# A change to a kernel

A Trainium2 kernel in raw Bass. Each change is traced through the code before it is run; then its result is given, and at the end why.

## The inputs

From the reference program:

~~~python
kernel_name = 'mk_prb_d1_jaxref_r8_d39e0a'
_drawn_inputs = setup_inputs
def setup_inputs(seed: int=0):
    np.random.seed(seed)
    _w = jnp.asarray
    def _L0_attn_setup():
        import jax, jax.numpy as jnp
        import numpy as np
        NUM_BUCKETS = 63
        def _rp_bucket(N):
            rel = jnp.arange(N)[None, :] - jnp.arange(N)[:, None]
            half = NUM_BUCKETS // 2
            return (jnp.clip(rel, -half, half) + half).astype(jnp.int32)
        key = jax.random.key(seed)
        ks = jax.random.split(key, 7)
        B, N, C, H = (4, 128, 128, 16)
        hd = C // H
        g = lambda k, shp, sc: jax.random.normal(k, shp, jnp.float32) * sc
        return {'x': g(ks[0], (B, N, C), 1.0), 'w_qkv': g(ks[1], (3 * C, C), C ** (-0.5)), 'w_proj': g(ks[2], (C, C), C ** (-0.5)), 'b_proj': jnp.zeros((C,), jnp.float32), 'rpe_q_table': g(ks[3], (H, hd, NUM_BUCKETS), 0.02), 'rpe_k_table': g(ks[4], (H, hd, NUM_BUCKETS), 0.02), 'rpe_v_table': g(ks[5], (H, NUM_BUCKETS, hd), 0.02)}
    _L0_attn_in = _L0_attn_setup()
    def _L0_ffn_setup():
        import jax, jax.numpy as jnp
        import numpy as np
        E = 64
        K = 6
        CAP = 64
        ROUTE_SCALE = 1.0
        key = jax.random.key(seed)
        ks = jax.random.split(key, 9)
        B, S, D, I = (2, 128, 128, 88)
        SI = 2 * I
        s = 0.02
        return {'x': jax.random.normal(ks[0], (B, S, D), jnp.float32), 'gate_w': jax.random.normal(ks[1], (E, D), jnp.float32) * s, 'gate_b': jnp.zeros((E,), jnp.float32), 'w1': jax.random.normal(ks[2], (E, I, D), jnp.float32) * s, 'w2': jax.random.normal(ks[3], (E, D, I), jnp.float32) * s, 'w3': jax.random.normal(ks[4], (E, I, D), jnp.float32) * s, 'ws1': jax.random.normal(ks[5], (SI, D), jnp.float32) * s, 'ws2': jax.random.normal(ks[6], (D, SI), jnp.float32) * s, 'ws3': jax.random.normal(ks[7], (SI, D), jnp.float32) * s}
    _L0_ffn_in = _L0_ffn_setup()
    _d = {'L0_attn_x': _L0_attn_in['x'], 'L0_attn_w_qkv': _L0_attn_in['w_qkv'], 'L0_attn_w_proj': _L0_attn_in['w_proj'], 'L0_attn_b_proj': _L0_attn_in['b_proj'], 'L0_attn_rpe_q_table': _L0_attn_in['rpe_q_table'], 'L0_attn_rpe_k_table': _L0_attn_in['rpe_k_table'], 'L0_attn_rpe_v_table': _L0_attn_in['rpe_v_table'], 'L0_ffn_gate_w': _L0_ffn_in['gate_w'], 'L0_ffn_gate_b': _L0_ffn_in['gate_b'], 'L0_ffn_w1': _L0_ffn_in['w1'], 'L0_ffn_w2': _L0_ffn_in['w2'], 'L0_ffn_w3': _L0_ffn_in['w3'], 'L0_ffn_ws1': _L0_ffn_in['ws1'], 'L0_ffn_ws2': _L0_ffn_in['ws2'], 'L0_ffn_ws3': _L0_ffn_in['ws3']}
    _x0 = _d['L0_attn_x']
    _d['L0_attn_x'] = jax.random.normal(jax.random.fold_in(jax.random.key(seed), 1), (4, 1024, 128), dtype=_x0.dtype)
    del _x0
    return _d
def setup_inputs(seed=0):
    import zlib
    import numpy as np
    out = dict(_drawn_inputs(seed))
    spreads = {'L0_attn_b_proj': (0.0, 0.367), 'L0_ffn_gate_b': (0.0, 0.8)}
    factors = {'L0_attn_rpe_q_table': 39.96,
     'L0_attn_rpe_k_table': 64.0,
     'L0_attn_rpe_v_table': 16.493,
     'L0_ffn_gate_w': 8.0,
     'L0_ffn_w1': 8.0,
     'L0_ffn_w2': 8.0,
     'L0_ffn_w3': 8.0,
     'L0_ffn_ws1': 8.0,
     'L0_ffn_ws2': 8.0,
     'L0_ffn_ws3': 8.0}
    for name, (base, spread) in spreads.items():
        noise = np.random.default_rng([zlib.crc32(name.encode()), seed]).standard_normal(out[name].shape)
        drawn = base * np.exp(spread * noise) if base else spread * noise
        out[name] = jnp.asarray(drawn.astype(out[name].dtype))
    for name, factor in factors.items():
        out[name] = (out[name] * factor).astype(out[name].dtype)
    return out
~~~

## The kernel

This version passes the check below. Parts that the changes do not touch are left out, as marked.

~~~python
import concourse.bass as bass
from concourse import mybir
from contextlib import ExitStack
class Sig:
    def __init__(self, sem):
        self.sem = sem
        self.n = 0
class Line:
    def __init__(self):
        self.q = []
        self.seen = {}
    def do(self, f, sig=None, by=1):
        if sig is None:
            self.q.append(f)
            return None
        sig.n += by
        self.q.append(lambda e: f(e).then_inc(sig.sem, by))
        return sig, sig.n
    def dma(self, sig, out, in_):
        return self.do(lambda e: e.dma_start(out, in_), sig, 16)
    def wait(self, sig, n=None):
        n = sig.n if n is None else n
        if n and n > self.seen.get(id(sig), 0):
            self.seen[id(sig)] = n
            self.q.append(lambda e: e.wait_ge(sig.sem, n))
    def after(self, *tokens):
        for t in tokens:
            if t is not None:
                self.wait(*t)
    def emit(self, e):
        for f in self.q:
            f(e)
class Area:
    def __init__(self, arena, start, cols):
        self.arena, self.at, self.end = arena, start, start + cols
    def carve(self, cols, dt=mybir.dt.float32):
        n = (cols + 1) // 2 if dt is mybir.dt.bfloat16 else cols
        n = (n + 7) // 8 * 8
        v = self.arena[:, self.at:self.at + n]
        self.at += n
        assert self.at <= self.end, (self.at, self.end)
        return (v if dt is mybir.dt.float32 else v.bitcast(dt))[:, 0:cols]
    def area(self, cols):
        a = Area(self.arena, self.at, cols)
        self.at += cols
        assert self.at <= self.end, (self.at, self.end)
        return a
def fused_block(nc, x, w_qkvT, w_qk, w_projT, b_proj, rk, rq, rv, rvL, rvR, gate_wT, gate_b,
# ... lines 49 to 52 left out
    ALU = mybir.AluOpType
    ACT = mybir.ActivationFunctionType
    AX = mybir.AxisListType
    T, NB, H, B = 4096, 32, 16, 4
    NU = B * H
    NT_ = 8 * NU
    LAG = 12
    MOE_AT = (16, 19, 25, 28, 29, 2)
    MOE_FROM = 170
    XNC, NVO = 5, 2
    BANDS, NR = (5, 8, 11, 14), 2
    C0, C1, X0, L1 = 2, 4, -7, 1
    R0, P0, DISP = 2, 20, 34
    TD = (2, 1, 2, 1, 1, 1, 1, 1, 1, 0, 0, 2)
    DW0, DW2 = 4, (6, 8, 10)
    SCALE = 8.0 ** -0.5
    EPS = 1e-5
    NEG = -3.0e38
    KA, KB = 99, 102
    def scratch(name, shape, dt):
        return nc.dram_tensor(name, shape, dt, kind="Internal").ap()
# ... lines 74 to 88 left out
    TX = T + 64
# ... lines 90 to 94 left out
    with ctx:
        def sig(name):
            return Sig(ctx.enter_context(nc.semaphore(name)))
        arena = ctx.enter_context(nc.sbuf_tensor("arena", [128, 51 * 1024], fp32))
        psum = ctx.enter_context(nc.psum_tensor("psum", [128, 4096], fp32))
        bank = lambda i: psum[:, 512 * i:512 * i + 512]
        psB, psA = psum[:, 0:1024], [bank(2), bank(3), bank(4)]
        PE, ACTL, DVE, POOL, SP = Line(), Line(), Line(), Line(), Line()
# ... lines 103 to 110 left out
        ident = carve(128)
# ... lines 112 to 119 left out
        NM = carve(24, bf16)
        NT = carve(128, bf16)
# ... lines 122 to 124 left out
        TK = [carve(3 * 128, bf16).rearrange("p (a n) -> p a n", a=3) for _ in range(2)]
        TQ = carve(128, bf16)
# ... lines 127 to 130 left out
        KLR = [aKLR.carve(2048, bf16).rearrange("p (a n) -> p a n", a=2) for _ in range(3)]
        OTl = Area(arena, keep_at + 1024, 1024).carve(1024)
        QS = [aKLR.carve(T, bf16), None]
        K0 = [aKLR.carve(T + 64, bf16), None]
        NSL = 24
        aDS = whole.area(3072 + NSL * 288 + 96)
        DS = aDS.carve(3072)
        DWb = aDS.carve(NSL * 288 + 96)
        VB = [carve(2 * NB * 9).rearrange("p (a n c) -> p a n c", a=2, c=9) for _ in range(2)]
        aP = whole.area(3072)
        P = [aP.carve(1024) for _ in range(3)]
        aWB = whole.area(32 * 192)
        WB = [aWB.carve(32 * 192).rearrange("p (n c) -> p n c", c=192), None]
# ... lines 144 to 150 left out
        TT = [aR3.carve(192 * 8).rearrange("p (u d) -> p u d", d=8) for _ in range(2)]
        OTs = aR3.carve(1024)
        NG = 16
        moe_at = aR3.at
        XG = [aR3.carve(256).rearrange("p (a c) -> p a c", a=2) for _ in range(2)]
        XB = aR3.carve(256)
        W13 = [aR3.carve(704) for _ in range(2)]
        W2 = [aR3.carve(512).rearrange("p (e n) -> p e n", e=4) for _ in range(2)]
        EX = aR3.carve(256)
        HG = aR3.carve(256)
        YO = [aR3.carve(256).rearrange("p (a n) -> p a n", a=2) for _ in range(2)]
# ... lines 162 to 166 left out
        aR3.at = aR3.end - 128
        RC = aR3.carve(128).rearrange("p (b n) -> p b n", b=4)
        def again(a, cols):
            start = a.end - cols
            return Area(arena, start, cols)
        XT = again(aR1, 4128).carve(T)
        r2 = again(aR2, 6144)
        X = r2.carve(T).rearrange("p (n c) -> p n c", c=128)
        r0 = again(aWB, 6144)
        HT = [a.carve(1024).rearrange("p (a n) -> p a n", a=2) for a in (r2, r0)]
# ... lines 177 to 182 left out
        XN = r3.carve(T).rearrange("p (n c) -> p n c", c=128)
# ... lines 184 to 189 left out
        WF = r3.carve(64).rearrange("p (a n) -> p a n", a=2)
        FAB = r3.carve(64).rearrange("p (a n) -> p a n", a=2)
# ... lines 192 to 196 left out
        LG = r3.carve(2048).rearrange("p (n c) -> p n c", c=64)
        VS = again(aDS, T).carve(T).rearrange("p (h n d) -> p h n d", h=H, d=8)
        rp = again(aWB, 6144)
        PC = [[rp.carve(3 * n, bf16).rearrange("p (a n) -> p a n", a=3) for n in (512, 512, 256)] for _ in range(3)]
# ... lines 201 to 207 left out
        SC = q3.carve(2048).rearrange("p (n c) -> p n c", c=64)
        SB = q3.carve(NB * 66).rearrange("p (n c) -> p n c", c=66)
        RB = q3.carve(NB * 66).rearrange("p (n c) -> p n c", c=66)
        Mk = q3.carve(2048, bf16).rearrange("p (n c) -> p n c", c=64)
        Cp = q3.carve(2048, bf16).rearrange("p (n c) -> p n c", c=64)
        Z = SB.rearrange("p n c -> p (n c)")[:, 0:2048].rearrange("p (n c) -> p n c", c=64)
        KP = RB.rearrange("p n c -> p (n c)")[:, 0:2048].rearrange("p (n c) -> p n c", c=64)
# ... lines 215 to 232 left out
        def stats_of(*tiles):
            DVE.wait(dX[tiles[0] // 4])
            for n in tiles:
                t = dve(lambda e, n=n: e.bn_stats(out=stats[:, n, :], in_=X[:, n, :]))
            DVE.after(t)
            for n in tiles:
                ev["mv", n // 4] = dve(lambda e, n=n: e.bn_aggr(out=mv[:, n, :], in_=stats[:, n, :]))
        def deviation(c):
            ACTL.after(ev["mv", c], tEps)
            ev["sd", c] = act(lambda e: e.activation(rstd[:, 4 * c:4 * c + 4], mv[:, 4 * c:4 * c + 4, 1], ACT.Sqrt, bias=eps))
        def norm(*tiles):
            c = tiles[0] // 4
            if tiles[0] % 4 == 0:
                DVE.after(ev["sd", c])
                ev["rs", c] = dve(lambda e: e.reciprocal(rstd[:, 4 * c:4 * c + 4], rstd[:, 4 * c:4 * c + 4]))
            DVE.after(ev["rs", c])
            for n in tiles:
                ev["xn", c] = dve(lambda e, n=n: e.tensor_scalar(XN[:, n, :], X[:, n, :], mv[:, n, 0:1], rstd[:, n:n + 1],
                                                                 op0=ALU.subtract, op1=ALU.mult))
        def transposes(c):
            PE.after(tIdent, tPs, ev["xn", c], ev.get(("xt", c - 1)))
            for i in range(4):
                t = pe(lambda e, i=i: e.transpose(bank(0)[:, 128 * i:128 * i + 128], XN[:, 4 * c + i, :], ident))
            ev["tr", c] = t
        def transposed(c):
            ACTL.after(ev["tr", c])
            ev["xt", c] = act(lambda e: e.activation(XT[:, 512 * c:512 * c + 512], bank(0), ACT.Copy))
        bank_of = lambda k: bank((1, 2, 3, 4, 6)[k % 5])[:, 0:256 if k % 3 == 2 else 512]
        def product(k):
            c, t = divmod(k, 3)
            PE.after(ev["xt", c], ev.get(("r", k - 5)))
            o = bank_of(k)
            if t < 2:
                ev["pr", k] = pe(lambda e: e.matmul(o, wqkv[:, 128 * t:128 * t + 128], XT[:, 512 * c:512 * c + 512],
                                                    start=True, stop=True))
                return
            PE.after(ev["wf"])
            for a in range(2):
                for i in range(2):
                    ev["pr", k] = pe(lambda e, a=a, i=i: e.matmul(
                        o[64 * i + 32 * a:64 * i + 32 * a + 32, :], WF[:, a, :],
                        XT[:, 512 * c + 256 * i:512 * c + 256 * i + 256], start=True, stop=True, skip_group_check=True))
        def values(c):
            for i in range(2):
                PE.after(ev.get(("v", c - 1, i)), ev["wf"])
                for k in range(2):
                    n = 4 * c + 2 * i + k
                    t = pe(lambda e, n=n, i=i, k=k: e.matmul(bank(5 + 2 * i)[:, 192 * k:192 * k + 192],
                                                             XT[:, 128 * n:128 * n + 128], wqkv[:, 256:448],
                                                             start=True, stop=True, skip_group_check=True))
                ev["pv", c, i] = t
        def values_out(c, i):
            o = bank(5 + 2 * i)[:, 0:384].rearrange("p (n c) -> p n c", c=192)
            n = slice(4 * c + 2 * i, 4 * c + 2 * i + 2)
            ACTL.after(ev["pv", c, i])
            ev["vs"] = t = act(lambda e: e.activation(VS[:, :, n, :].rearrange("p h n d -> p n h d"),
                                                      o[:, :, 0:128].rearrange("p n (h d) -> p n h d", h=16), ACT.Copy))
            DVE.after(t)
            ev["v", c, i] = dve(lambda e: e.tensor_copy(LG[:, n, :], o[:, :, 128:192]))
        def first_piece(k):
            c, t = divmod(k, 3)
            n = 256 if t == 2 else 512
            ACTL.after(ev["pr", k])
            if c >= 3:
                ACTL.wait(dPc[c % 3], 64 * (c // 3))
            p = act(lambda e: e.activation(PC[c % 3][t][:, 0, :], bank_of(k), ACT.Copy))
            DVE.after(p, ev.get(("p3", k - 3)))
            ev["r", k] = dve(lambda e: e.tensor_tensor(Rs[:, t, 0:n], bank_of(k), PC[c % 3][t][:, 0, :], ALU.subtract))
        def other_pieces(k):
            c, t = divmod(k, 3)
            n = 256 if t == 2 else 512
            ACTL.after(ev["r", k])
            p = act(lambda e: e.activation(PC[c % 3][t][:, 1, :], Rs[:, t, 0:n], ACT.Copy))
            POOL.after(p)
            ev["p3", k] = pool(lambda e: e.tensor_tensor(PC[c % 3][t][:, 2, :], Rs[:, t, 0:n], PC[c % 3][t][:, 1, :], ALU.subtract))
            SP.after(ev["p3", k])
            if t < 2:
                SP.dma(dPc[c % 3], (QPd, KPd)[t][:, :, 512 * c:512 * c + 512], PC[c % 3][t])
                return
            for i in range(2):
                SP.dma(dPc[c % 3], FUd[:, :, 512 * c + 256 * i:512 * c + 256 * i + 256], PC[c % 3][t][64 * i:64 * i + 64])
        def pieces_out():
            return [(g, g.n) for g in dPc]
        def constant_rows(b):
            four = lambda v, lo, hi: v[lo:hi, :].unsqueeze(1).to_broadcast([hi - lo, 4, 1024])
            SP.dma(dC, QS[b][48:99, :].rearrange("p (r n) -> p r n", r=4), four(cst[0], 48, 99))
            SP.dma(dC, K0[b][48:102, 32:32 + T].rearrange("p (r n) -> p r n", r=4), four(cst[1], 48, 102))
            ev["const", b] = SP.dma(dC, TK[b][48:96, :, 0:127],
                                    cst[4, 48:96, 384:768].rearrange("p (a n) -> p a n", a=3)[:, :, 0:127])
        def operand_edges(b):
            POOL.after(ev.get("xtused") if b else None)
            pool(lambda e: e.memset(K0[b][:, 0:32], 0.0))
            ev["edge", b] = pool(lambda e: e.memset(K0[b][:, 32 + T:64 + T], 0.0))
        spare = [(bank(5 + i), sig(f"spare{i}_taken")) for i in range(3)]
        order = [0, 1, 2]
        def next_spare(keep=False):
            i = order.pop(0)
            if not keep:
                order.append(i)
            o, free = spare[i]
            PE.wait(free)
            return (i, o, free) if keep else (o, free)
        def spares_taken():
            return [(g, g.n) for _, g in spare]
        sB, sA, sAfree = sig("pe_scoresT"), sig("pe_scores"), sig("scores_read")
        sP, sPV, sWB = sig("p_ready"), sig("pe_pv"), sig("window_ready")
        sNM = sig("neg_max")
        dPV = [sig(f"dma_pv{i}") for i in range(2)]
        dM = [sig(f"dma_m{i}") for i in range(2)]
        dQS = [sig(f"dma_qs{i}") for i in range(2)]
        dK0 = [sig(f"dma_k0{i}") for i in range(2)]
        dTQ, dVs, dFX = sig("dma_tq"), sig("dma_vs"), sig("dma_far")
        dTK = [sig(f"dma_tk{i}") for i in range(2)]
        dTT = [sig(f"dma_tt{i}") for i in range(2)]
        dKLR = [sig(f"dma_klr{i}") for i in range(3)]
        dDW = [sig(f"dma_dw{i}") for i in range(3)]
        dDWo, dOT = sig("dma_dw_out"), sig("dma_ot_out")
        def rows_of(d, h, first, reps, step, c):
            return bass.AP(tensor=d.tensor, offset=(8 * h * 3 + first) * T + c.start,
                           ap=[[step * T, reps], [3 * T, 8], [1, c.stop - c.start]])
        def far_rows(h, a):
            return FUd[32 * a + 2 * h:32 * a + 2 * h + 2].rearrange("r a n -> (r a) n")
        def group(v, g):
            return v.rearrange("r (n g s) -> r g n s", g=4, s=32)[:, g]
        def clear_far(i):
            v = FXd.rearrange("g r a n -> (g r a n)").rearrange("(i k n) -> i k n", i=8, k=8)[i]
            ev["clear"] = SP.dma(dFX, v, cst[4, 0:48, :].rearrange("r n -> (r n)").unsqueeze(0).to_broadcast([8, 48 * 1024]))
        def expand_far(g):
            SP.after(ev["clear"], *pieces_out())
            ev["FX"] = SP.dma(dFX, group(FXd[g].rearrange("r a n -> (r a) n"), g), group(FUd.rearrange("r a n -> (r a) n"), g))
        def load_far(h, a, sg, o, c):
            if h == 0:
                for g in range(4):
                    t = SP.dma(sg, group(o[6 * g:6 * g + 6, :], g), group(far_rows(h, a)[:, c], g))
                return t
            SP.after(ev["FX"])
            return SP.dma(sg, o, FXd[:, 32 * a + 2 * h:32 * a + 2 * h + 2, :, c].rearrange("g r a n -> g (r a) n"))
        def load_q(h):
            b, c = h % 2, slice(0, T)
            SP.after(ev.get(("TQx", h - 1)))
            ev["TQ", h] = SP.dma(dTQ, TQ[0:48, 0:127], TQd[h])
            SP.after(ev.get(("B", 32 * (h - 1) - 1)), ev.get(("A", 32 * (h - 1) - 1)))
            for r, first, reps in ((0, 0, 3), (3, 1, 2), (5, 2, 1)):
                SP.dma(dQS[b], QS[b][8 * r:8 * r + 8 * reps, :], rows_of(QPd, h, first, reps, 0, c))
            SP.after(ev["const", b])
            ev["Q", h] = load_far(h, 0, dQS[b], QS[b][48:72, :], c)
        def load_k(h):
            b, c = h % 2, slice(0, T)
            k = slice(32, 32 + T)
            ev["TK", h] = SP.dma(dTK[b], TK[b][0:48, :, 0:127], TKd[h].unsqueeze(1).to_broadcast([48, 3, 127]))
            for r, first, reps in ((0, 0, 3), (3, 0, 2), (5, 0, 1)):
                SP.dma(dK0[b], K0[b][8 * r:8 * r + 8 * reps, k], rows_of(KPd, h, first, reps, 1, c))
            ev["K", h] = load_far(h, 1, dK0[b], K0[b][72:96, k], c)
        def load_head(h):
            load_q(h)
            load_k(h)
        def load_values(h):
            SP.after(ev.get(("VB", h - 1)), ev["vout"])
            ev["Vs", h] = SP.dma(dVs, Vs, Vd[h])
        def add_clipped(h, *sides):
            b = h % 2
            DVE.after(ev["Vs", h], ev.get(("PV", 32 * (h - 1) - 1)), ev["ones", b])
            for a in sides:
                ev["VB", h] = dve(lambda e, a=a: e.tensor_tensor(
                    VB[b][:, a, :, 0:8], Vs.rearrange("p (n d) -> p n d", d=8),
                    tvl[:, a, 8 * h:8 * h + 8].unsqueeze(1).to_broadcast([128, NB, 8]), ALU.add))
        def load_tables(h):
            b = h % 2
            SP.after(ev.get(("OTAB", h - 2)), ev["bands"], ev["routed"])
            for t, lo, n, w in ((T0d, 0, 128, 255), (TLd, 128, 32, 159), (TRd, 160, 32, 159)):
                src = bass.AP(tensor=t.tensor, offset=h * w * 8, ap=[[8, 128], [1, 8 * n]])
                ev["TT", h] = SP.dma(dTT[b], TT[b][:, lo:lo + n, :].rearrange("p u d -> p (u d)"), src)
        def load_klr(u):
            h, b = divmod(u, 4)
            s, k0 = u % 3, K0[h % 2]
            SP.after(ev.get(("B", 8 * (u - 2) - 1)), ev.get(("A", 8 * (u - 2) - 1)), ev["K", h])
            c = slice(32 + 1024 * b, 32 + 1024 * b + 1024)
            SP.dma(dKLR[s], KLR[s][0:48, :, :], k0[0:48, c].unsqueeze(1).to_broadcast([48, 2, 1024]))
            ev["KLR", u] = SP.dma(dKLR[s], KLR[s][96:99, :, :], FUd[32 + 2 * h:34 + 2 * h, :, 1024 * b:1024 * b + 1024].rearrange("r a n -> a r n"))
        def load_dw(u):
            h, b = divmod(u, 4)
            s = u % 3
            SP.after(ev.get(("B", 8 * (u - 2) - 1)), ev.get(("Af", 16 * (u - 2) - 1)), ev["DWo", h], ev["zero", s])
            for g in range(4):
                v = DWb[32 * g:32 * g + 32, 8 * s * 288:(8 * s + 8) * 288].rearrange("p (n c) -> p n c", c=288)
                src = DWd[h].rearrange("(b n g) (s c) -> b g s n c", b=4, n=8, s=32)[b, g]
                ev["DW", u] = SP.dma(dDW[s], v[:, :, 96 + 32 * g:192 + 32 * g], src)
        def dw_expand(h):
            DVE.after(ev["TQ", h], ev.get(("DWq", h - 1)))
            p = TQ[0:48, 0:96].ap
            src = bass.AP(tensor=TQ.tensor, offset=TQ.offset, ap=[list(p[0])[:1] + [48], [1, 32], [1, 96]])
            ev["TQx", h] = dve(lambda e: e.tensor_copy(TQx[0:48, :, :], src))
        def dw_q(h, s0, ns):
            b = h % 2
            PE.after(ev["Q", h], ev["TQx", h], ev["const", b])
            o, free = next_spare()
            for i in range(ns):
                s = s0 + i
                t = pe(lambda e, i=i, s=s: e.matmul(o[:, 96 * i:96 * i + 96], QS[b][0:72, s:s + 4065:32], TQx[0:72, 31 - s, :],
                                                    start=True, stop=True, skip_group_check=True))
            ev["DWq", h] = t
            ACTL.after(t, ev.get(("DWo", h - 1)))
            ACTL.do(lambda e: e.activation(DS[:, 96 * s0:96 * (s0 + ns)], o[:, 0:96 * ns], ACT.Copy), free)
            ev["DWqs", h] = spares_taken()
        def dw_k(h, k):
            b = h % 2
            PE.after(ev["K", h], ev["TK", h])
            o, free = next_spare()
            for i in range(16):
                c = 16 * k + i - 32
                a = 0 if c < 0 else 1 if c < 32 else 2
                t = pe(lambda e, i=i, a=a, c=c: e.matmul(
                    o[:, 32 * i:32 * i + 32], K0[b][0:96, 32 + c:32 + c + 4065:32], TK[b][0:96, a, 63 - c:95 - c],
                    start=True, stop=True, skip_group_check=True))
            DVE.after(t, *ev["DWqs", h])
            v = DS.rearrange("p (s c) -> p s c", c=96)[:, :, 16 * k:16 * k + 16]
# ... lines 449 to 452 left out
        def dw_tasks(h):
            out, s0 = [], 0
            for ns in (5, 5, 5, 5, 4, 4, 4):
                out.append(lambda s0=s0, ns=ns: dw_q(h, s0, ns))
                s0 += ns
            return out + [lambda i=i: dw_k(h, i) for i in range(6)]
        def otab(h, c, b0=0, b1=4):
# ... lines 460 to 464 left out
            W = WB[b]
            w4 = W.rearrange("p (b n) c -> p b n c", b=4)
            for kk in range(2):
                k = 2 * c + kk
                for part in range(2):
                    if part == 1 and not (k < 2 or k > 5):
                        continue
                    for tau in range(4):
# ... lines 473 to 489 left out
                        st = first[tau]
                        first[tau] = False
                        last = kk == 1 and tau == 3 and (part == 1 or 2 <= k <= 5)
                        t = pe(lambda e, o=o, lhs=lhs, rhs=rhs, st=st, last=last: e.matmul(
                            o, lhs, rhs, start=st, stop=last, skip_group_check=True))
            ev["OTAB", h] = t
            ACTL.after(t, ev.get(("OTd", h if b0 else h - 1)) if b0 or h + 1 < H else None, ev.get("routed"))
            s = OTs if h + 1 < H else OTl
            ACTL.after(ev.get(("OTl", h)))
# ... lines 499 to 501 left out
            if c == 3:
                SP.after(*spares_taken())
                ev["OTd", h] = SP.dma(dOT, OTd[:, h] if b0 == 0 else OLd[:, 0], s)
        def parts(ib, half):
            lo, hi = 512 * half, 512 * half + 512
            w0, w1 = max(0, 128 * ib - 32), min(1024, 128 * ib + 160)
            cut = ((False, 0, w0), (True, w0, w1), (False, w1, 1024))
            return [(w, max(a, lo), min(z, hi)) for w, a, z in cut if max(a, lo) < min(z, hi)]
        def a_half(n, half):
            u, ib = divmod(n, 8)
            h, b = divmod(u, 4)
            hb, s = h % 2, u % 3
            t = 2 * n + half
            ps = psA[t % 3]
            lo, hi = 512 * half, 512 * half + 512
            PE.after(ev["Q", h], ev["K", h], ev["KLR", u], ev["const", hb], ev.get(("Af", t - 3)))
            lhs = QS[hb][0:KA, 1024 * b + 128 * ib:1024 * b + 128 * ib + 128]
            ops = []
            for kind, a, z in (("L", 0, 128 * ib), ("0", 128 * ib, 128 * ib + 128), ("R", 128 * ib + 128, 1024)):
                a, z = max(a, lo), min(z, hi)
                if a < z:
                    ops.append((a, z, K0[hb][0:KA, 32 + 1024 * b + a:32 + 1024 * b + z] if kind == "0"
                                else KLR[s][0:KA, "LR".index(kind), a:z]))
            for i, (a, z, rhs) in enumerate(ops):
                last = i == len(ops) - 1
                PE.do(lambda e, a=a, z=z, rhs=rhs, i=i, last=last: e.matmul(
                    ps[:, a - lo:z - lo], lhs, rhs, start=i == 0, stop=last, skip_group_check=True),
                    sA if last else None)
            ev["A", n] = (sA, sA.n)
            m = mx[u % 2]
            slot = (8 * s + ib) * 288 + 128 - 128 * ib
            DVE.after(ev["A", n], ev["DW", u], ev.get(("Af", t - 2)))
            if ib == 0:
                DVE.after(ev.get(("NM", u - 2)), ev["mx"])
            c = 3 * half
            for w, a, z in parts(ib, half):
                if w:
                    ev["Af", t] = DVE.do(lambda e, a=a, z=z: e.tensor_tensor_reduce(
                        out=dump[t % 2][:, 0:z - a], in0=ps[:, a - lo:z - lo], in1=DWb[:, slot + a:slot + z],
                        scale=1.0, scalar=NEG, op0=ALU.add, op1=ALU.max, accum_out=m[:, ib, 3 * half:3 * half + 1]), sAfree)
                else:
                    c += 1
                    ev["Af", t] = DVE.do(lambda e, a=a, z=z, c=c: e.tensor_reduce(
                        out=m[:, ib, c:c + 1], in_=ps[:, a - lo:z - lo], axis=AX.X, op=ALU.max), sAfree)
            if ib == 7 and half == 1:
                neg_max(u, ev["Af", t])
            for f in nm_ops[:2]:
                f()
            del nm_ops[:2]
        nm_ops = []
        def neg_max(u, read):
            m = mx[u % 2]
            def op(f, *tokens):
                def g():
                    DVE.after(ev.get(("NM", "last")), *[ev.get(t) if t[0] == "MT" else t for t in tokens])
                    ev["NM", "last"] = ev["NM", u] = DVE.do(f, sNM)
                nm_ops.append(g)
            op(lambda e: e.tensor_reduce(out=mm, in_=m[:, :, :], axis=AX.X, op=ALU.max), read)
            op(lambda e: e.tensor_scalar(NM[:, 0:8], mm, -1.0, None, op0=ALU.mult), ("MT", u - 1))
            op(lambda e: e.scalar_tensor_tensor(out=mr, in0=mm, scalar=-1.0, in1=NM[:, 0:8], op0=ALU.mult, op1=ALU.subtract))
            op(lambda e: e.tensor_copy(NM[:, 8:16], mr))
            op(lambda e: e.tensor_tensor(NM[:, 16:24], mr, NM[:, 8:16], ALU.subtract))
        def m_rows(u):
            h, b = divmod(u, 4)
            PE.after(ev["NM", u], ev["identb"])
            o, free = next_spare()
            ev["MT", u] = pe(lambda e: e.matmul(o[0:24, 0:128], NM[:, :], identb, start=True, stop=True))
            ACTL.after(ev["MT", u], ev.get(("M", u - 1)))
            t = ACTL.do(lambda e: e.activation(NT[0:24, :], o[0:24, 0:128], ACT.Copy), free)
            L = SP if u + 1 < NU else ACTL
            L.after(t)
            ev["M", u] = L.dma(dM[u % 2], QS[h % 2][99:102, 1024 * b:1024 * b + 1024], NT[0:24, :])
        def b_half(n, half):
            u, j = divmod(n, 8)
            h, b = divmod(u, 4)
            hb, s = h % 2, u % 3
            lo, hi = 512 * half, 512 * half + 512
            PE.after(ev["M", u], *ev.get(("Bf", n - 1, half), ()))
            ops = []
            for kind, a, z in (("R", 0, 128 * j), ("0", 128 * j, 128 * j + 128), ("L", 128 * j + 128, 1024)):
                a, z = max(a, lo), min(z, hi)
                if a < z:
                    if kind == "0":
                        lhs = K0[hb][0:KB, 32 + 1024 * b + 128 * j:32 + 1024 * b + 128 * j + 128]
                    else:
                        lhs = KLR[s][0:KB, "LR".index(kind), 128 * j:128 * j + 128]
                    ops.append((psB[:, a:z], lhs, QS[hb][0:KB, 1024 * b + a:1024 * b + z], False))
            def slot(ib, x0, rows):
                c = (8 * s + ib) * 288 + x0
                return DWb[rows, c:c + 128]
            if j + 1 < 8 and (j + 1) // 4 == half:
                r = slice(0, 32)
                ops.append((psB[:, 128 * j + 128:128 * j + 160], slot(j + 1, 0, r), ident[r, 0:32], True))
            if j // 4 == half:
                r = slice(0, 128)
                ops.append((psB[:, 128 * j:128 * j + 128], slot(j, 128, r), ident[r, :], True))
            if j >= 1 and (j - 1) // 4 == half:
                r = slice(64, 128)
                ops.append((psB[:, 128 * j - 64:128 * j], slot(j - 1, 256, r), ident[r, 64:128], True))
            for i, (o, lhs, rhs, tr_) in enumerate(ops):
                last = i == len(ops) - 1
                t = PE.do(lambda e, o=o, lhs=lhs, rhs=rhs, tr_=tr_, i=i, last=last: e.matmul(
                    o, lhs, rhs, is_transpose=tr_, start=i == 0, stop=last, skip_group_check=True),
                    sB if last else None)
            ev["B", n] = t
            Pn = P[n % 3]
            ACTL.after(t, ev.get(("PV", n - 3)))
            ev["P", n] = ACTL.do(lambda e: e.activation(Pn[:, lo:hi], psB[:, lo:hi], ACT.Exp), sP)
            a, z = max(lo, 128 * j - 32), min(hi, 128 * j + 160)
            if a < z:
                if j == 0 and u % 4 == 0:
                    ACTL.after(ev.get(("OTAB", h - 2)), ev.get("residual"))
                W = WB[h % 2][:, n % 32, a - 128 * j + 32:z - 128 * j + 32]
                ACTL.do(lambda e: e.activation(W, psB[:, a:z], ACT.Exp), sWB)
            ev["WB", n] = (sWB, sWB.n)
            ev["Bf", n, half] = ev["P", n], ev["WB", n]
        def pv(n):
            u, j = divmod(n, 8)
            h, b = divmod(u, 4)
            Pn = P[n % 3].rearrange("p (n g s) -> p n g s", g=4, s=32)
            V = VB[h % 2]
            PE.after(ev["P", n], ev["VB", h])
            if j == 0:
                ev["V"] = next_spare(keep=True)
            i, o, free = ev["V"]
            for a in ((0, 1) if j else (0,)):
                r = slice(j, 8) if a == 0 else slice(0, j)
                for g in range(4):
                    last = g == 3 and (j == 0 or a == 1)
                    t = PE.do(lambda e, a=a, g=g, r=r: e.matmul(
                        o[32 * g:32 * g + 9, 32 * r.start:32 * r.stop], V[:, a, 8 * b + j, :], Pn[:, r, g, :],
                        start=j == 0, stop=j == 7, skip_group_check=True), sPV if last else None)
            ev["PV", n] = t
            if j == 7:
                DVE.after(t, (dPV[u % 2], dPV[u % 2].n), (dSl[(b - 2) % 4], dSl[(b - 2) % 4].n))
                t = DVE.do(lambda e: e.tensor_copy(PVs[u % 2], o[:, 0:256]), free)
                order.append(i)
                SP.after(t)
                if h >= HE:
                    L = SP if n + 1 < NT_ else ACTL
                    L.after(t)
                    late_sums(L, h, b, PVs[u % 2])
                if n + 1 < NT_:
# ... lines 645 to 650 left out
        def dispatch():
            POOL.after(ev["routed"], ev["slots"], ev["init"])
            for n in range(NB):
                for k in range(6):
                    POOL.do(lambda e, n=n, k=k: e.indirect_dma_start(
                        out=SLd, out_offset=ix(ap=Sidx[:, n, k:k + 1], axis=0), in_=tokid[:, n:n + 1], in_offset=None,
                        bounds_check=4095, oob_is_err=False), dSc, 16)
            for a in range(2):
                r = slice(64 * a, 64 * a + 64)
                t = pool(lambda e, a=a, r=r: e.iota(ie[r, :], pattern=[[2, 32]], base=a, channel_multiplier=0))
            POOL.wait(dSc)
            for o, w in ((Tg, 128), (Ts[0:64, :], 64)):
                POOL.do(lambda e, o=o, w=w: e.dma_start(o, SLd.rearrange("(i p) o -> p (i o)", p=w),
                                                        allow_slow_non_contiguous=True), dTb, 16)
            POOL.wait(dTb)
            POOL.after(t)
            POOL.after(pool(lambda e: e.tensor_scalar(Wi, Tg, 64, None, op0=ALU.mult)))
            POOL.after(pool(lambda e: e.tensor_tensor(Wi, Wi, ie, ALU.add)))
            POOL.after(ev["wout"], ev["xnout"], ev["residual"])
            gather(0)
            for i in range(32):
                POOL.do(lambda e, i=i: e.indirect_dma_start(
                    out=Wt[:, i:i + 1], out_offset=None, in_=Wd, in_offset=ix(ap=Wi[:, i:i + 1], axis=0),
                    bounds_check=TX * 64 - 1, oob_is_err=False), dWg, 16)
        def gather(q):
            POOL.after(ev.get(("E1", q - 2)))
            for a in range(2):
                ev["XG", q] = POOL.do(lambda e, a=a: e.indirect_dma_start(
                    out=XG[q % 2][:, a, :], out_offset=None, in_=XNd, in_offset=ix(ap=Tg[:, 2 * q + a:2 * q + a + 1], axis=0),
                    bounds_check=TX - 1, oob_is_err=False), dXG[q % 2], 16)
        def load_experts(q):
            SP.after(ev.get(("E3", q - 2)), ev["routed"])
            SP.dma(dEW[q % 2], W13[q % 2], w13[q])
            ev["EW", q] = SP.dma(dEW[q % 2], W2[q % 2][0:88].rearrange("p e n -> p (e n)"), w2g[q])
        def moe1(q):
            if q + 1 < NG:
                gather(q + 1)
                load_experts(q + 1)
            PE.after(ev["XG", q])
            o, free = next_spare()
            for a in range(2):
                ev["E1", q] = pe(lambda e, a=a: e.transpose(o[:, 128 * a:128 * a + 128], XG[q % 2][:, a, :], ident))
            ACTL.after(ev["E1", q], ev.get(("E2", q - 1)))
            ev["XB", q] = ACTL.do(lambda e: e.activation(XB, o[:, 0:256], ACT.Copy), free)
        def moe2(q):
            PE.after(ev["EW", q], ev["XB", q])
            o, free = next_spare()
            for w in range(2):
                for i in range(4):
                    ev["E2", q] = pe(lambda e, w=w, i=i: e.matmul(
                        o[0:88, 256 * w + 64 * i:256 * w + 64 * i + 64], W13[q % 2][:, 352 * w + 88 * i:352 * w + 88 * i + 88],
                        XB[:, 64 * i:64 * i + 64], start=True, stop=True, skip_group_check=True))
            ACTL.after(ev["E2", q], ev.get(("HG", q - 1)))
            x1 = act(lambda e: e.activation(EX[0:88, :], o[0:88, 0:256], ACT.Tanh, scale=0.5))
# ... lines 705 to 710 left out
        def moe3(q):
# ... lines 712 to 723 left out
            for i in range(4):
                a, r = i // 2, slice(64 * (i % 2), 64 * (i % 2) + 64)
                POOL.wait(dYa)
                ev["Y", q] = POOL.do(lambda e, i=i, a=a, r=r: e.indirect_dma_start(
                    out=Yd, out_offset=ix(ap=Ts[0:64, 4 * q + i:4 * q + i + 1], axis=0), in_=YO[q % 2][r, a, :],
                    in_offset=None, bounds_check=TX - 1, oob_is_err=True, compute_op=ALU.add), dYa, 16)
        HE = 12
        late_area = Area(arena, moe_at, 51 * 1024 - 128 - moe_at)
        XO = late_area.carve(T).rearrange("p (b n g s) -> p b n g s", b=4, n=8, g=4)
        RCE = late_area.carve(512)
        d_area, b_area, w_area = again(aDS, 3072 + NSL * 288 + 96), again(aKLR, 4128), again(aWB, 6144)
        ON = [a.carve(1024) for a in (d_area, d_area, b_area, w_area)]
        RS = [a.carve(1024) for a in (d_area, b_area, b_area, w_area)]
# ... lines 737 to 739 left out
        YR = [v[:, 0:1024].rearrange("p (n c) -> p n c", c=128) for v in (
# ... lines 741 to 749 left out
        def experts_done():
            return ev["Y", NG - 1], ev["Y", NG - 2], (oPE, ev["E3", NG - 1][1])
        def early_sums():
            SP.after(*experts_done(), *[ev["PVd", u] for u in (4 * HE - 1, 4 * HE - 2)])
            for i in range(2):
                v = hb(PVd[0:HE])[:, 64 * i + 8:64 * i + 41:32, :]
                t = SP.dma(dSu, RCE[48 * i:48 * i + 48, :].rearrange("p (g n) -> p g n", g=2), v)
            for i in range(4):
                def f(i=i):
                    DVE.after(t)
                    v = RCE[0:96, 128 * i:128 * i + 128]
                    ev["RCE"] = dve(lambda e: e.reciprocal(v, v))
                dve_later.append(f)
        def early_sums_out():
            SP.after(ev["RCE"])
            for i in range(2):
                ev["RSd"] = SP.dma(dRs, RSd[0:HE].rearrange("h b n -> (h b) n")[:, 512 * i:512 * i + 512],
                                   RCE[48 * i:48 * i + 48, :])
        def load_terms(L, sg, o2, b0, b1, h0, h1, o=OTd, oh=0):
            for p in range(4):
                v = o.rearrange("(t r) h d n -> t r h d n", r=4)[:, 3 - p, h0 - oh:h1 - oh, :, 256 * p + 64 * b0:256 * p + 64 * b1]
                t = L.dma(sg, o2[8 * h0:8 * h1, :, p, :], v.rearrange("t h d n -> (h d) t n"))
            return t
        def load_sums(L, sg, b, h0, h1):
            for g in range(4):
                t = L.dma(sg, ON[b][8 * h0:8 * h1, 256 * g:256 * g + 256], PVd[h0:h1, b % 4, 32 * g:32 * g + 8, :])
            return t
        def load_recip(L, sg, b, h0, h1):
            return L.dma(sg, RS[b][8 * h0:8 * h1, :], RSd[h0:h1, b, :].unsqueeze(1).to_broadcast([h1 - h0, 8, 1024]))
        def combine(L, f, b, on_, rs_, o2_, r):
            for g in range(4):
                on = on_[r, 256 * g:256 * g + 256].rearrange("p (n k z) -> p n k z", n=8, k=2)
                o2 = o2_[r].rearrange("p t q (n k) -> p n k (t q)", k=8)[:, :, 2 * g:2 * g + 2, :]
                t = f(lambda e, on=on, o2=o2: e.tensor_tensor(on, on, o2, ALU.add))
            L.after(t)
            for g in range(4):
                on, rs = (v[r, 256 * g:256 * g + 256].rearrange("p (n s) -> p n s", n=8) for v in (on_, rs_))
                t = f(lambda e, g=g, on=on, rs=rs: e.tensor_tensor(XO[r, b, :, g, :], on, rs, ALU.mult))
            return t
        def clear_last():
            DVE.after(ev["B", 8 * (4 * H - 2) - 1], ev["A", 8 * (4 * H - 2) - 1])
            ev["OTl", H - 1] = dve(lambda e: e.memset(OTl, 0.0))
        def early(b):
            POOL.after(ev["RSd"], ev["DWo", H - 1], ev["OTd", HE - 1], ev.get(("XE", b - 1)))
            r = slice(0, 8 * HE)
            for g in range(4):
                POOL.dma(dE, ON[0][r, 256 * g:256 * g + 256], PVd[0:HE, b, 32 * g:32 * g + 8, :])
            POOL.dma(dE, RS[0][r], RSd[0:HE, b, :].unsqueeze(1).to_broadcast([HE, 8, 1024]))
            POOL.after(load_terms(POOL, dE, O2E, b, b + 1, 0, HE))
            ev["XE", b] = combine(POOL, pool, b, ON[0], RS[0], O2E, r)
        def late_sums(L, h, b, src):
            ev["SU", b] = L.dma(dSl[b], RC[32 * (h - HE):32 * (h - HE) + 32, b, :], src[8:105:32, :])
        def late_recip(b, h0, h1):
            r = slice(32 * (h0 - HE), 32 * (h1 - HE))
            DVE.after(ev["SU", b])
            ev["RC", b, h0] = dve(lambda e: e.reciprocal(RC[r, b, :], RC[r, b, :]))
        def late_sums_out(L, b, h0, h1):
            L.after(ev["RC", b, h0])
            r = slice(32 * (h0 - HE), 32 * (h1 - HE))
            ev["RSl", b] = L.dma(dRl[b], RSd[h0:h1, b, :], RC[r, b, :])
        def late_in(b, h1=H):
            SP.after(*[ev["PVd", 4 * (h1 - 1) + b - i] for i in (0, 1)],
                     ev["B", 32 * (H - 1) - 1], ev["A", 32 * (H - 1) - 1], ev["DWo", H - 1])
            if b == 3:
                SP.after(ev["OTd", H - 2], ev["OTAB", H - 2])
                load_terms(SP, dL[3], O2L[1], 3, 4, HE, h1)
            load_sums(SP, dL[b], b, HE, h1)
        def late_recip_in(b, h1=H):
            SP.after(ev["RSl", b])
            ev["late", b] = load_recip(SP, dL[b], b, HE, h1)
        def late_terms():
            SP.after(ev["OTAB", H - 2], ev["OTd", H - 1])
            ev["terms"] = load_terms(SP, dT, O2L[0], 0, 3, HE, H)
        def late(b):
            L, f = (POOL, pool) if b == 1 else (DVE, dve)
            L.after(ev["late", b], ev["terms"])
            ev["XL", b] = combine(L, f, b, ON[b], RS[b], O2L[0][:, :, :, 64 * b:64 * b + 64], slice(8 * HE, 128))
        def load_rest(b):
            SP.after(*experts_done(), ev["B", 32 * (H - 1) - 1], ev["A", 32 * (H - 1) - 1], ev["DWq", H - 1], ev["OTAB", H - 2 if b == 2 else H - 3])
            ev["YR", b] = SP.dma(dYr, YR[b], Yd[1024 * b:1024 * b + 1024, :].rearrange("(n p) c -> p n c", p=128))
        def last_out():
            pvs = PVs[(NU - 1) % 2]
            SP.after(*spares_taken())
            for g in range(4):
                SP.dma(dL[3], ON[3][8 * H - 8:8 * H, 256 * g:256 * g + 256], pvs[32 * g:32 * g + 8, :])
            late_sums_out(ACTL, 3, H - 1, H)
            SP.after(ev["OTd", H - 1])
            load_terms(SP, dL[3], O2L[1], 3, 4, H - 1, H, OLd, H - 1)
            ACTL.after(ev["RSl", 3])
            DVE.after(load_recip(ACTL, dL[3], 3, H - 1, H))
            ev["XL", 3] = combine(DVE, dve, 3, ON[3], RS[3], O2L[1], slice(8 * HE, 128))
# ... lines 841 to 854 left out
        def shared(c, a):
            xs = slice(512 * c, 512 * c + 512)
            PE.after(ev["xt", c], (dIn[2], dIn[2].n))
            o, free = next_spare()
            t = pe(lambda e: e.matmul(o[0:88, :], ws13[:, 88 * a:88 * a + 88], XT[:, xs], start=True, stop=True))
            ACTL.after(t, ev.get(("z", c - 2)), *(pieces_out() if c == 1 else ()))
            s = ACTL.do(lambda e: e.activation(HT[c % 2][0:88, a, :], o[0:88, :], ACT.Silu), free)
            o2, free2 = next_spare()
            t = pe(lambda e: e.matmul(o2[0:88, :], ws13[:, 176 + 88 * a:264 + 88 * a], XT[:, xs], start=True, stop=True))
            ev["xtused"] = t
            DVE.after(s, t)
            ev["ht", c, a] = DVE.do(lambda e: e.tensor_tensor(HT[c % 2][0:88, a, :], o2[0:88, :], HT[c % 2][0:88, a, :], ALU.mult), free2)
        def shared_out(c):
            PE.after(ev["ht", c, 0], ev["ht", c, 1])
            o, free = next_spare()
            for i in range(4):
                for a in range(2):
                    t = pe(lambda e, i=i, a=a: e.matmul(o[:, 128 * i:128 * i + 128], HT[c % 2][0:88, a, 128 * i:128 * i + 128],
                                                        ws2[0:88, a, :], start=a == 0, stop=a == 1, skip_group_check=True))
            ev["z", c] = t
            DVE.after(t, ev["bp", c // 2])
            ev["y", c] = DVE.do(lambda e: e.tensor_tensor(
                X[:, 4 * c:4 * c + 4, :], o.rearrange("p (n c) -> p n c", c=128), X[:, 4 * c:4 * c + 4, :], ALU.add), free)
        def bc(v, n):
            return v.unsqueeze(2).to_broadcast([128, NB, n])
        def chain(f):
            DVE.after(ev.get("chain"))
            ev["chain"] = dve(f)
        def less_max(i):
            DVE.after(ev["v", 7, 1])
            if i == 0:
                chain(lambda e: e.tensor_reduce(out=gm, in_=LG[:, :, :], axis=AX.X, op=ALU.max))
            else:
                chain(lambda e: e.tensor_tensor(LG[:, :, :], LG[:, :, :], bc(gm, 64), ALU.subtract))
        def exponentials():
            v = LG.rearrange("p n c -> p (n c)")
            ACTL.after(ev["chain"])
            ev["exp"] = act(lambda e: e.activation(v, v, ACT.Exp))
# ... lines 893 to 905 left out
        def best(g):
            DVE.after(ev["sb", g], ev["chain"])
            for n in range(8 * g, 8 * g + 8):
                t = dve(lambda e, n=n: e.max(out=M8[:, n, :], in_=SB[:, n, 0:64]))
            DVE.after(t)
            ev["chain"] = dve(lambda e: e.memset(M8[:, 8 * g:8 * g + 8, 6:8], -1.0e30))
# ... lines 912 to 928 left out
        def weights_out(g):
            r = slice(8 * g, 8 * g + 8)
            SP.after(ev["w", g])
            ev["wout"] = SP.dma(dW, Wd[0:T * 64, :].rearrange("(n p e) o -> p n (e o)", p=128, e=64)[:, r], SC[:, r, :])
# ... lines 933 to 945 left out
            def later(n0):
                DVE.after(z)
                for n in range(n0, n0 + 4):
                    ev["chain"] = dve(lambda e, n=n: e.max(out=Z8[:, n, :], in_=Z[:, n, :]))
                if n0 == 28:
                    chain(lambda e: e.tensor_scalar(bad[:, :, :], Z8[:, :, :], 0.0, 1.0e6, op0=ALU.is_equal, op1=ALU.mult))
                    chain(lambda e: e.scalar_tensor_tensor(out=Sidx[:, :, :], in0=Z8[:, :, :], scalar=-1.0, in1=bad[:, :, :],
                                                           op0=ALU.add, op1=ALU.add))
                    ev["routed"] = ev["chain"]
# ... lines 955 to 988 left out
        tEps = dve(lambda e: e.memset(eps, EPS))
        POOL.wait(dIn[0])
        tq = pool(lambda e: e.tensor_scalar(tab[:, 1, :], tab[:, 1, :], SCALE, 0.0, op0=ALU.mult, op1=ALU.add))
        ev["tab"] = tq
# ... lines 993 to 1002 left out
        def bands(k):
            POOL.after(tBand, (dIn[1], dIn[1].n))
            o, i, z, n = ((t0[:, 96:159, :], rv3, 0, 63), (t0[:, 159:255, :], rv3[:, 62:63, :].to_broadcast([16, 96, 8]), 0, 96),
                          (tl[:, 128:159, :], rv3[:, 0:31, :], 0, 31), (trr[:, 0:31, :], rv3[:, 32:63, :], 62, 31))[k]
            t = pool(lambda e: e.tensor_tensor(o, i, rv3[:, z:z + 1, :].to_broadcast([16, n, 8]), ALU.subtract))
            if k == 3:
                SP.after(t)
                for d, v in ((T0d, T0s), (TLd, TLs), (TRd, TRs)):
                    ev["bands"] = SP.dma(dBand, d, v[0:16, :])
        stats_of(0, 1, 2, 3)
        deviation(0)
        norm(0, 1, 2, 3)
        DVE.wait(dIn[0])
        DVE.after(ev["tab"])
        t = dve(lambda e: e.tensor_scalar(wqkv[:, 0:128], wqkv[:, 0:128], SCALE, None, op0=ALU.mult))
# ... lines 1018 to 1101 left out
        PRE = (1, 3, 5, 6, 12)
# ... lines 1103 to 1158 left out
        at = lambda h, st, *f: finish.setdefault(32 * h + st, []).extend(f)
# ... lines 1160 to 1262 left out
        for b in range(4):
            out_proj(b, 0)
            out_proj(b, 1)
        SP.wait(dOut)
        block = ctx.enter_context(nc.Block())
        @block.sync
        def _(e):
            SP.emit(e)
        @block.scalar
        def _(e):
            ACTL.emit(e)
        @block.vector
        def _(e):
            DVE.emit(e)
        @block.gpsimd
        def _(e):
            POOL.emit(e)
        @block.tensor
        def _(e):
            PE.emit(e)
# ... lines 1283 to 1308 left out
    def f(name):
        return np.asarray(inputs["L0_" + name])
    def t(a):
        return np.ascontiguousarray(np.swapaxes(a, -1, -2))
# ... lines 1313 to 1332 left out
def kernel(**inputs):
# ... lines 1334 to 1340 left out
    for name, a in arrays_of(inputs, _np, _ml.bfloat16).items():
        arrays[f"in_{name}_dram"] = a
        args[name] = nc.dram_tensor(f"in_{name}_dram", a.shape, _mybir.dt.from_np(a.dtype), kind="ExternalInput").ap()
    out = nc.dram_tensor("out_0_dram", (4096, 128), _mybir.dt.float32, kind="ExternalOutput").ap()
# ... lines 1345 to 1348 left out
~~~

## The check

Each version is built for the chip and then run in the instruction-level simulator with its race detector on. The run must end, and the outputs must be finite and agree with the reference within bounds. A version can fail by a data race, a semaphore race, a deadlock, NaN or inf, wrong values, a read of memory that it has not written, or a refusal by the build. The simulator fills memory that was never written with NaN and refuses most reads of bytes that still belong to an earlier tile.

## Change 1, to the kernel above

~~~diff
--- before.py
+++ after.py
@@ -596,8 +596,8 @@
                 r = slice(0, 128)
                 ops.append((psB[:, 128 * j:128 * j + 128], slot(j, 128, r), ident[r, :], True))
             if j >= 1 and (j - 1) // 4 == half:
-                r = slice(64, 128)
-                ops.append((psB[:, 128 * j - 64:128 * j], slot(j - 1, 256, r), ident[r, 64:128], True))
+                r = slice(96, 128)
+                ops.append((psB[:, 128 * j - 32:128 * j], slot(j - 1, 256, r), ident[r, 96:128], True))
             for i, (o, lhs, rhs, tr_) in enumerate(ops):
                 last = i == len(ops) - 1
                 t = PE.do(lambda e, o=o, lhs=lhs, rhs=rhs, tr_=tr_, i=i, last=last: e.matmul(
~~~

### Trace

1. The only hunk is in `b_half`, in the branch `if j >= 1 and (j - 1) // 4 == half`. The row slice goes from 64:128 to 96:128. The output goes from `psB[:, 128*j-64:128*j]` to `psB[:, 128*j-32:128*j]`, and the identity from `ident[64:128, 64:128]` to `ident[96:128, 96:128]`. Touched are PSUM banks 0 and 1 (`psB`), the `DWb` slots and `ident`. No semaphore, wait or tile changes.

2. What the term holds. In `a_half`, `slot = (8*s+ib)*288 + 128 - 128*ib`, so column x of slot ib is the key at 128*ib + x - 128. For key tile j and query tile j-1, keys start at x = 128 + 128 = 256. `slot(j - 1, 256, r)` reads x 256..383: 32 columns of its own slot and the first 96 of the next.

3. Which rows are nonzero there? `load_dw` writes partitions 32g..32g+31 at `96+32*g:192+32*g`.
   - g=0 has x 96..191.
   - g=1 has 128..223.
   - g=2 has 160..255.
   - g=3 has 192..287.

   Only g=3, partitions 96..127, reaches x 256..287. Row group 2 ends at 255, exactly short of the read.

4. Do the other columns hold data? x 288..383 is x 0..95 of the next slot, and no group writes below 96. The last slot, 23, starts at 6624, and its read ends at 6624+384 = 7008. `DWb` has 24*288+96 = 7008 columns, so it is in bounds. Cells outside the bands come from the clearing that `ev["zero", s]` names; its lines are not printed, but the old operand read the same columns on a superset of rows. The dropped rows 64..95 are unwritten by the band DMA at these columns. The max in `a_half` reads window cells outside each row's band as a score addend, which needs those cells to be zero. The dropped contribution is therefore zero.

5. Mapping of outputs. A transpose of [32 rows, 128 columns] gives [128, 32]. Row 96+i is query 128*(j-1)+96+i = 128*j-32+i, which lands in column 128*j-32+i. The new output slice starts there. `ident[96:128, 96:128]` is the diagonal block, so it is a 32 by 32 identity. Shapes agree: K=32, M=128, N=32.

6. Trips.
   - j=1, half 0: output 96..127.
   - j=4: (j-1)//4 = 0, so half 0, output 480..511, the end of bank 0.
   - j=5, half 1: output 608..639, bank 1.
   - j=7, half 1: output 864..895.

   None crosses a bank. j=0 has no such term.

7. Do columns 128*j-64..128*j-33 now go without a write? The "R", "0" and "L" score matmuls cover 0..1023 between them, clipped to the half, and the first has `start`. Those columns keep their accumulated score, and the term they lose is zero. The other accumulations set and use has_written bits on columns already covered. The transpose operand is fp32, so the 1- or 2-byte rule that never accumulates does not apply.

8. Could a new row tile collide with another TensorE write to the same bank? The Trainium skill's PSUM page warns about different row tiles writing one bank at once. The preceding instruction is the 0:128 transpose in the same half or, at j=4, a score matmul with KB = 102 rows. Both occupy row group 3, as the new instruction does, so they do not run on disjoint row tiles. The instruction is last in its group, and the next writer of that bank waits for `ev["Bf", n-1, half]`, the Exp reads.

9. Does the completion signal still cover the readers? `last` attaches `sB` to this final op when the branch is taken. The skill's tensor page gives matmuls completing in program order, so the Exp on `psB[:, lo:hi]` and the window Exp wait for all ops. DVE's reads of the slot and the refill by `load_dw` keep their waits on `ev["B", ...]`.

10. Is a moving and stationary start at partition 96 legal? The old start was 64, while the sister term uses 0:32, so an operand start at 96 is new among the printed matmuls. The skill's tensor page lists row tile positions 0/32/64/96 taken from the operands' start partition, and 32 rows from 96 fit exactly. Both inputs start at 96. Output starts at partition 0 with 128 columns of the array. The builder's own check is not printed; the stated hardware rule admits it.

11. Weighing: values are identical, coverage is complete and ordering is unchanged. The riskiest new access is the fp32 transpose from partitions 96..127. The row tile rule admits it, and the g=3 band 192..287 makes those rows sufficient. The remaining doubt is a builder refusal of start 96. The forecast is a pass.

Verdict before the run: it passes the check (chance of passing: 62 in 100).

### Result

The version failed with a data race.

~~~text
PsumBankConflict: PSUM bank conflict (core 0): PE WRITE(psum) and the earlier PE WRITE(psum) both use PSUM bank 0, partitions 0-31, and nothing orders them: the earlier instruction is PE instruction #393 and engine PE is only synchronized with PE instructions through #385. PSUM collision: two Tensor Engine matmuls from different row tiles (stationary operands at SBUF partitions 0 and 96, tiling mode 32x128) write the same PSUM bank quadrant (partitions 0-127 and 0-127) without ordering. The PE array runs different row tiles of one tiling mode concurrently; on trn2 this is NRT error 1004 (PSUM_COLLISION) at 4 or more fp32 columns per matmul and silently wrong sums at 1-2 columns.
Prior Instruction I-13334 :  PE Matmult out=[dt.float32@psum_set+256:[[4096, 128], [1, 32]]] in=[dt.float32@arena_set:[[52224, 32], [1, 32]], dt.float32@arena_set+15040:[[52224, 32], [1, 128]]] start_tensor_calc=False stop_tensor_calc=False is_transpose=True tile_size=(32, 128) tile_position=(0, 0) 
Current Instruction I-13336 :  PE Matmult out=[dt.float32@psum_set+96:[[4096, 128], [1, 32]]] in=[dt.float32@arena_set+5013600:[[52224, 32], [1, 32]], dt.float32@arena_set+5028224:[[52224, 32], [1, 128]]] start_tensor_calc=False stop_tensor_calc=True is_transpose=True tile_size=(32, 128) tile_position=(96, 0)  update:S[pe_scoresT]++1
~~~

## Trying a fix

The message pairs a prior PE transpose at `tile_position=(0, 0)`, output column 256, with the current one at `(96, 0)`, output column 96. With j = 1 these are the `slot(j + 1, 0, r)` and `slot(j - 1, 256, r)` terms of one `b_half` group in bank 0. `r = slice(96, 128)` set it off: the old 64 rows gave another tiling mode, whereas now both are 32x128. The 128-row transpose between them does not order them. The pair recurs at j = 2, 5 and 6. PE must wait for the first term's completion before the last. A self-wait on `sB` supplies that and keeps the narrowed operand; widening the first term to 64 rows would read cells whose clearing is not printed.

~~~diff
--- before.py
+++ after.py
@@ -599,9 +599,12 @@
                 r = slice(96, 128)
                 ops.append((psB[:, 128 * j - 32:128 * j], slot(j - 1, 256, r), ident[r, 96:128], True))
+            both = 1 <= j < 7 and (j - 1) // 4 == half == (j + 1) // 4
             for i, (o, lhs, rhs, tr_) in enumerate(ops):
                 last = i == len(ops) - 1
+                if both and last:
+                    PE.wait(sB)
                 t = PE.do(lambda e, o=o, lhs=lhs, rhs=rhs, tr_=tr_, i=i, last=last: e.matmul(
                     o, lhs, rhs, is_transpose=tr_, start=i == 0, stop=last, skip_group_check=True),
-                    sB if last else None)
+                    sB if last or both and i == len(ops) - 3 else None)
             ev["B", n] = t
             Pn = P[n % 3]
~~~

Where both edge terms occur, the first is third from last, so its `sB` increment is the latest count when `PE.wait(sB)` is built; the row-96 transpose then starts after it. The extra increments, four per unit and 256 in all, enter `sig.n`, so reader tokens still name the last operation. The wait is on an earlier PE instruction and cannot deadlock. The remaining risk is a left-out line that assumes `sB` counts or a later conflict; both look small. Chance of passing: 88 in 100.

The patched version passed the check.

The run confirms that one self-wait for each such pair removes the reported conflict and that no further failure shows in the check; the patched version was not run on a chip. It cures the fault: the left edge transpose has completed before the row-96 one starts. PE now waits at that point for j = 1, 2, 5 and 6. The 32-row slice stays. "The old 64 rows gave another tiling mode" remains an inference, since no message prints the old tile size. No other printed place shows the same slip.

## Why change 1 failed

The message states the deciding rule: row tiles of one tiling mode run concurrently and may not write one bank quadrant unordered. The Trainium skill's PSUM page agrees for two TensorE writes from different row tiles. Before the change the last operand had 64 rows, so it likely ran in another tiling mode than the 32-row one, and no wait stood between them.

Harm on a chip is unclear. The skill reports error 1004 for such writes, but here a 128-row transpose stands between them and matmuls complete in program order; whether it keeps them apart was not run.

The trace in hindsight. Step 8 went wrong. It cited the row tile warning, then tested only "the preceding instruction" and closed with "so they do not run on disjoint row tiles". It assumed that a row group shared with the neighbour orders the new write against everything earlier in the group. Step 6 listed j=1 and its output 96..127 but not the other edge at 256..287. Step 10 had both facts, "the sister term uses 0:32" and a new start at 96, and used them only for operand legality. Comparing heights 32 and 64 before the change with 32 and 32 after it would have raised the question of two row tiles of one mode. Step 11's "ordering is unchanged" fails for the same reason: no wait changed, but the pair now needed one. Step 4 also has a small slip: this term reads slot j-1, at most 6 within its eight, so the highest slot it reads is 22, whose read ends at 6336+384 = 6720, not slot 23 and 7008; the bound still holds. Step 9 has another: in `a_half` the DVE reads of the slot wait for `ev["A", n]`, `ev["DW", u]` and an earlier `ev["Af", ...]`, not for `ev["B", ...]`; of the two it names, only the refill by `load_dw` waits for `ev["B", ...]`, and the change touches none of these waits. Steps 3 and 5 hold, and the patched version keeps the 32-row slice that rests on them.

To carry over. When a change alters the row count or start partition of a matmul or transpose, compare its tiling mode and row tile with every write to the same PSUM bank after the last PE instruction that PE is synchronized with, not only with its neighbour. Two writes to one bank quadrant from different row tiles of one tiling mode need to be ordered, as by a semaphore wait between them.
